# A change to a kernel

A Trainium2 kernel in raw Bass. Each change is traced through the code before it is run; then its result is given, and at the end why.

## The inputs

From the reference program:

~~~python
kernel_name = 'mk_prb_d2_jaxref_r8_a6f717'
~~~

The reference program's inputs, by name, type and shape:

~~~text
L0_attn_hidden_states: float32 [4, 512, 256]
L0_attn_Wq: float32 [256, 256]
L0_attn_Wk: float32 [256, 256]
L0_attn_Wv: float32 [256, 256]
L0_attn_Wo: float32 [256, 256]
L0_attn_gate: float32 [1, 16, 1, 1]
L0_ffn_gate_w: float32 [8, 256]
L0_ffn_gate_proj: float32 [8, 176, 256]
L0_ffn_up_proj: float32 [8, 176, 256]
L0_ffn_down_proj: float32 [8, 256, 176]
L1_attn_log_decay: float32 [16]
L1_attn_Wq: float32 [256, 256]
L1_attn_Wk: float32 [256, 256]
L1_attn_Wv: float32 [256, 256]
L1_attn_Wo: float32 [256, 256]
L1_attn_Wg1: float32 [256, 16]
L1_attn_Wg2: float32 [16, 256]
L1_attn_norm_w: float32 [256]
L1_ffn_w_router: float32 [256, 8]
L1_ffn_w_gate: float32 [8, 256, 512]
L1_ffn_w_up: float32 [8, 256, 512]
L1_ffn_w_down: float32 [8, 512, 256]
~~~

## The kernel

This version passes the check below. Parts that the changes do not touch are left out, as marked.

~~~python
from contextlib import ExitStack
import concourse.bass as bass
from concourse import mybir
F32 = mybir.dt.float32
F32R = mybir.dt.float32r
BF16 = mybir.dt.bfloat16
U32 = mybir.dt.uint32
I32 = mybir.dt.int32
ALU = mybir.AluOpType
ACT = mybir.ActivationFunctionType
AX_X = mybir.AxisListType.X
P = 128
BATCHES = 4
SEQ = 512
TOK = BATCHES * SEQ
TILES = SEQ // P
D = 256
KT = D // P
HEADS = 16
HD = D // HEADS
HG = 4
GROUPS = HEADS // HG
HH = HEADS // KT
EPS = 1e-5
E = 8
# ... lines 26 to 40 left out
def three(nc, out, pairs, last=True, start=True):
    n = len(pairs)
    for i, (ah, al, bh, bl) in enumerate(pairs):
        nc.tensor.matmul(out, ah, bh, start=start and i == 0, stop=False, skip_group_check=True)
        nc.tensor.matmul(out, ah, bl, start=False, stop=False, skip_group_check=True)
        mm = nc.tensor.matmul(out, al, bh, start=False, stop=last and i == n - 1, skip_group_check=True)
    return mm
# ... lines 48 to 55 left out
class Norm:
# ... lines 57 to 62 left out
        self.vare_done, self.rstd_done, self.xn_done = sem("ln_vare"), sem("ln_rstd"), sem("ln_xn")
# ... lines 64 to 70 left out
    def rows(self, xacc, b, t):
        return xacc[:, bass.ds(b * TILES + t, 1), :].rearrange("p a d -> p (a d)")
    def moments(self, dve, b, xacc):
        nc = self.nc
        for t in range(TILES):
            last = nc.vector.bn_stats(self.stats[:, t, :], self.rows(xacc, b, t))
# ... lines 77 to 98 left out
        self.copied, self.top_done, self.gap_done = sem("rt_copied"), sem("rt_top"), sem("rt_gap")
        self.exp_done, self.step, self.comb_done = sem("rt_exp"), sem("rt_step"), sem("rt_comb")
# ... lines 101 to 167 left out
def layer0_front(nc, io, scratch, keep):
    with ExitStack() as ctx:
        def sb(name, shape, dt=F32):
            return ctx.enter_context(nc.sbuf_tensor("a_" + name, shape, dt))
# ... lines 172 to 174 left out
        ident, cos, sin, = sb("ident", [P, P]), sb("cos", [P, SEQ]), sb("sin", [P, SEQ])
        headmask = sb("headmask", [P, MW])
        wqk = [sb(f"wqk{i}", [P, KT, 2 * D], F32R) for i in range(2)]
# ... lines 178 to 182 left out
        norm, routing = Norm(nc, sb, sem), Routing(nc, sb, sem)
        xn = sb("xn", [P, TILES, D])
        kf = xn
        xT = [sb(f"xT{i}", [P, KT, SEQ], F32R) for i in range(2)]
# ... lines 187 to 197 left out
        psG = ctx.enter_context(nc.psum_tensor("a_psG", [P, 4, SEQ], F32))
# ... lines 199 to 203 left out
        ones, xT_ps, xhi, xlo, xf_hi, xf_lo = (sem(n) for n in ("ones", "xT_ps", "xhi", "xlo", "xf_hi", "xf_lo"))
        logits_ps, combT_ps, cT_copied, qk_ps, v_ps, v_copied, kfT_ps, kf_copied, memory_ps, memory_copied = (
# ... lines 206 to 214 left out
        pieces = []
# ... lines 216 to 227 left out
        def last_use(j, slots):
            j, batch = j % FT0, j // FT0 * FT0
            last = j - slots if j >= slots else max(m for m in range(FT0) if m % slots == j % slots) - FT0
            return max(batch + last + 1, 0)
        def loop(eng, run):
            with eng.Fori(0, BATCHES - 1) as b:
                run(b, False)
            run(BATCHES - 1, True)
# ... lines 236 to 311 left out
        def _(pool):
# ... lines 313 to 320 left out
                def step(n):
                    half = slice(KT * i, KT * (i + 1))
                    pool.wait_ge(part_done[0], 2 * n + i + 1)
                    pool.wait_ge(features, 2 * n + i + 1)
                    nc.gpsimd.tensor_tensor(qk[:, half, :], qk[:, half, :], parts[0][:, half, :],
                                            ALU.subtract).then_inc(rest_done, 1)
                return step
            def third(i):
                def step(n):
                    half = slice(KT * i, KT * (i + 1))
                    pool.wait_ge(part_done[1], 2 * n + i + 1)
                    pool.wait_ge(parts_stored, 48 * n)
                    nc.gpsimd.tensor_tensor(parts[2][:, half, :], qk[:, half, :], parts[1][:, half, :],
                                            ALU.subtract).then_inc(part_done[2], 1)
# ... lines 335 to 338 left out
            steps = {(0, 0): (power,), (8, 0): (rest(0),), (9, 0): (third(0), rest(1)), (10, 0): (third(1),)}
# ... lines 340 to 349 left out
        def _(act):
# ... lines 351 to 370 left out
                def step(n):
                    half = slice(KT * i, KT * (i + 1))
                    act.wait_ge(min_done, 2 * n + i + 1)
                    nc.scalar.activation(rot[:, half, :], rot[:, half, :], ACT.Exp).then_inc(exp_done, 1)
                return step
            def first(i):
                def step(n):
                    half = slice(KT * i, KT * (i + 1))
                    act.wait_ge(rotated, 2 * n + i + 1)
                    act.wait_ge(parts_stored, 48 * n)
                    nc.scalar.activation(parts[0][:, half, :], qk[:, half, :], ACT.Copy).then_inc(part_done[0], 1)
                return step
            def second(i):
                def step(n):
                    half = slice(KT * i, KT * (i + 1))
                    act.wait_ge(rest_done, 2 * n + i + 1)
                    nc.scalar.activation(parts[1][:, half, :], qk[:, half, :], ACT.Copy).then_inc(part_done[1], 1)
                return step
# ... lines 389 to 404 left out
            steps = {(2, 0): (copy_xT,), (3, 1): (gap_exp,), (6, 1): (exp_part(0), first(0)), (7, 1): (exp_part(1),),
# ... lines 406 to 414 left out
        def _(dve):
# ... lines 416 to 446 left out
                def step(n):
                    dve.wait_ge(qk_ps, 2 * n + i + 1)
                    dve.wait_ge(qf_stored, 16 * n)
                    dve.wait_ge(kfT_ps, n)
                    dve.wait_ge(part_done[2], 2 * n)
                    for h in range(KT):
                        nc.vector.tensor_tensor(qk[:, 2 * i + h, :], psT[:, h, :], cos[:, :], ALU.mult)
                        nc.vector.tensor_tensor(rot[:, 2 * i + h, :], psT[:, 1 - h, :], sin[:, :],
                                                ALU.mult).then_inc(sined, 1)
                    dve.wait_ge(sined, 4 * n + 2 * i + 2)
                    nc.vector.tensor_tensor(qk[:, 2 * i, :], qk[:, 2 * i, :], rot[:, 2 * i, :], ALU.subtract)
                    nc.vector.tensor_tensor(qk[:, 2 * i + 1, :], qk[:, 2 * i + 1, :], rot[:, 2 * i + 1, :],
                                            ALU.add).then_inc(rotated, 1)
                    dve.wait_ge(rotated, 2 * n + i + 1)
                    half = slice(KT * i, KT * (i + 1))
                    nc.vector.tensor_scalar(rot[:, half, :], qk[:, half, :], 0.0, None, ALU.min).then_inc(min_done, 1)
                return step
            def feature(i):
                def step(n):
                    half = slice(KT * i, KT * (i + 1))
                    dve.wait_ge(exp_done, 2 * n + i + 1)
                    nc.vector.scalar_tensor_tensor(rot[:, half, :], qk[:, half, :], 0.0, rot[:, half, :],
                                                   ALU.max, ALU.add).then_inc(features, 1)
                return step
            def copy_xTf(n):
                dve.wait_ge(gate_up_ps, FT0 * n)
                dve.wait_ge(xlo, n + 1)
                nc.vector.tensor_copy(xTf[1][:, :, :], xT[1][:, :, :].bitcast(F32)).then_inc(xf_lo, 1)
# ... lines 475 to 483 left out
            steps = {(0, 0): (moments,), (1, 0): (normalise,), (2, 0): (split_xT,), (3, 0): (route,), (4, 0): (route_weights,),
# ... lines 485 to 493 left out
            dve.wait_ge(x_in, 16 * (BATCHES - 1))
# ... lines 495 to 499 left out
        def _(pe):
# ... lines 501 to 521 left out
            def turn_x(n):
                pe.wait_ge(memory_copied, KT * n)
                pe.wait_ge(norm.xn_done, TILES * n + TILES)
                for t in range(TILES):
                    for k in range(KT):
                        mm = nc.tensor.transpose(psT[:, k, t * P:(t + 1) * P], xn[:, t, k * P:(k + 1) * P], ident[:, :])
                mm.then_inc(xT_ps, 1)
# ... lines 529 to 536 left out
            def turn_comb(n):
                pe.wait_ge(routing.comb_done, n + 1)
                for t in range(TILES):
                    mm = nc.tensor.transpose(psT[0:E, 1, t * P:(t + 1) * P], comb[:, t, :], ident[:, :])
                mm.then_inc(combT_ps, 1)
            def project_qk(i):
                def step(n):
                    if i == 0:
                        pe.wait_ge(routing.copied, n + 1)
                        pe.wait_ge(cT_copied, n + 1)
                    else:
                        pe.wait_ge(sined, 4 * n + 2)
                    for m in range(KT):
                        c = slice((KT * i + m) * P, (KT * i + m + 1) * P)
                        mm = three(nc, psT[:, m, :], [(wqk[0][:, k, c], wqk[1][:, k, c], xT[0][:, k, :], xT[1][:, k, :])
                                                      for k in range(KT)])
                    mm.then_inc(qk_ps, 1)
                return step
            def project_v(n):
# ... lines 556 to 560 left out
                mm.then_inc(v_ps, 1)
# ... lines 562 to 569 left out
            def memorise(n):
                pe.wait_ge(kf_copied, n + 1)
                for k in range(KT):
                    for t in range(TILES):
                        mm = nc.tensor.matmul(psT[:, 0, MW * k:MW * (k + 1)], kf[:, t, k * P:(k + 1) * P],
                                              v32[:, t, HH * k:HH * (k + 1), 0:HD + 1], start=t == 0, stop=t == TILES - 1,
                                              skip_group_check=True)
                mm.then_inc(memory_ps, 1)
            steps = {(1, 1): (turn_x,), (2, 1): (logits,), (4, 1): (turn_comb,), (5, 1): (project_qk(0),),
                     (6, 1): (project_qk(1),), (7, 1): (project_v,), (8, 1): (turn_kf,), (9, 1): (memorise,)}
            at_first = dict(steps)
# ... lines 581 to 587 left out
            def run(b, last):
                for t in tiles(b, last, tile, steps):
                    down(b, t)
            loop(pe, run)
RW = E + HD
PSLOTS = 2
def middle(nc, io, scratch, keep):
    with ExitStack() as ctx:
        def sb(name, shape, dt=F32):
            return ctx.enter_context(nc.sbuf_tensor("b_" + name, shape, dt))
# ... lines 598 to 603 left out
        ident, identb = sb("ident", [P, P]), sb("identb", [P, P], BF16)
        qst = [sb(f"qst{g}", [STACKM, HG, SEQ], BF16) for g in range(GROUPS)]
        kst = [sb(f"kst{g}", [STACKM, HG, SEQ], BF16) for g in range(GROUPS)]
        vst = [sb(f"vst{g}", [P, TILES, HG * VW]) for g in range(GROUPS)]
        probs = [sb(f"probs{k}", [P, HG, SEQ]) for k in range(PSLOTS)]
        negmax = [sb(f"negmax{i}", [P, TILES, HG]) for i in range(2)]
        nmparts = [sb(f"nmparts{i}", [P, TILES, 2, HG], BF16) for i in range(2)]
        nmT = [sb(f"nmT{i}", [2 * HG, SEQ], BF16) for i in range(2)]
        outT = sb("outT", [P, GROUPS, SEQ])
        norm, routing = Norm(nc, sb, sem), Routing(nc, sb, sem)
        sel = sb("sel", [P, HG * (HD + 1)])
        gates = sb("gates", [P, 2, HEADS])
        after, before = sb("after", [P, P]), sb("before", [P, 1])
# ... lines 617 to 619 left out
        wo, wg2 = sb("wo", [P, KT, D]), sb("wg2", [HD, D])
        rqk, rkv = outT[:, 0:KT, :], outT[:, KT:2 * KT, :]
        rr = sb("rr", [P, KT, RW])
        wqk = [sb(f"wqk{i}", [P, KT, 2 * D], F32R) for i in range(2)]
        wkv = [sb(f"wkv{i}", [P, KT, 2 * D], F32R) for i in range(2)]
        wr = [sb(f"wr{i}", [P, KT, RW], F32R) for i in range(2)]
        qf = sb("qf", [P, KT, SEQ])
        scale, both = sb("scale", [P, 2, HEADS]), sb("both", [P, 2, D])
        combined = sb("combined", [P, TILES, D])
        xn = combined
        combT = sb("combT", [P, KT, SEQ])
        kk = combT[:, :, :].rearrange("p k (t n) -> p (k t) n", n=D)
        xT = [sb(f"xT{i}", [P, KT, SEQ], F32R) for i in range(2)]
# ... lines 633 to 635 left out
        low, lowT, sg = sb("low", [P, TILES, HD]), sb("lowT", [HD, SEQ]), sb("sg", [P, TILES, D])
# ... lines 637 to 641 left out
        psX = ctx.enter_context(nc.psum_tensor("b_psX", [P, 2, SEQ], F32))
        ident_in, ones, identb_done = sem("ident_in"), sem("ones"), sem("identb")
        stack_in, max_in, max_out = sems("stack_in", GROUPS), sems("max_in", GROUPS), sem("max_out")
        scores_ready, scores_used = sem("scores_ready"), sems("scores_used", 2)
        probs_used = sem("probs_used")
        rows_ready, rows_used = sem("rows_ready"), sems("rows_used", 2)
        negmax_hi, negmax_parts = sem("negmax_hi"), sem("negmax_parts")
        nmT_ready, nmT_copied, out_copied = sem("nmT_ready"), sem("nmT_copied"), sem("out_copied")
        consts_in, weights_in, w_hi, w_lo, tables, masked, g_done, omg_done, padded = (
            sem(n) for n in ("consts_in", "weights_in", "w_hi", "w_lo", "tables", "masked", "g_done", "omg_done", "padded"))
        qf_in, heads_ps, recips, scaled, terms, combined_done = (
            sem(n) for n in ("qf_in", "heads_ps", "recips", "scaled", "terms", "combined"))
        combT_ps, combT_done, y_ps, residual_done, xT_ps, xhi, xlo = (
            sem(n) for n in ("combT_ps", "combT_done", "y_ps", "residual", "xT_ps", "xhi", "xlo"))
        xn_stored = keep["xn_stored"]
        half_ps, half_done, rest_done, qd_done, kd_done = (
            sem(n) for n in ("half_ps", "half", "rest", "qd", "kd"))
        part_done = sems("part", 3)
        part_stored, stored = keep["part_stored"], keep["stored"]
        low_ps, low_done, lowT_ps, lowT_done, gate_ps, gate_done, kk_ps, kk_done, v_ps, v_done = (
            sem(n) for n in ("low_ps", "low", "lowT_ps", "lowT", "gate_ps", "gate", "kk_ps", "kk", "v_ps", "v"))
        LOADED = 16 * (2 * len(Q_PARTS) + 1)
        CONSTS, WEIGHTS = 8 * 16, 8 * 16
# ... lines 665 to 674 stand in the diff
                batch(b + 1, b, False)
# ... lines 676 to 682 stand in the diff
            return psM if alone(n) else psX
        block = ctx.enter_context(nc.Block())
        @block.sync
        def _(sp):
            def load(b, g):
                for op, dst, order in ((0, qst, Q_PARTS), (1, kst, K_PARTS)):
                    for i, part in enumerate(order):
                        row = (g % 2) * HG * HD
                        src = scratch["parts"][b, part, KT * op + g // 2, row:row + HG * HD, :]
                        sp.dma_start(dst[g][i * HD:(i + 1) * HD, :, :],
                                     src.rearrange("(h d) t -> d h t", d=HD)).then_inc(stack_in[g], 16)
                sp.dma_start(vst[g][:, :, :], scratch["v"][b, :, g * HG * VW:(g + 1) * HG * VW]
                             .rearrange("(t p) n -> p t n", p=P)).then_inc(stack_in[g], 16)
            def send_max(n, g, i, before=None):
                sp.wait_ge(nmT_copied, n)
                if before is not None:
                    sp.wait_ge(max_in[(g - 1) % GROUPS], before)
                sp.dma_start(scratch["max"], nmT[i][:, :]).then_inc(max_out, 16)
                sp.wait_ge(max_out, 16 * n)
                sp.dma_start(qst[g][STACK:STACKM, :, :],
                             scratch["max"].rearrange("(a h) t -> a h t", a=2)).then_inc(max_in[g], 16)
            load(0, 0)
            sp.dma_start(ident[:, :], io["ident"]).then_inc(ident_in, 16)
            load(0, 1)
            for dst, src in ((sel[:, :], io["sel17"]), (after[:, :], io["after"]), (rel[:, :], io["rel"]), (causal[:, :], io["causal"]),
# ... lines 708 to 711 left out
            routing.load(sp, io)
            for dst, src in ((rqk[:, :, 0:D], "Wq1"), (rqk[:, :, D:2 * D], "Wk1"), (rkv[:, :, 0:D], "Wk1"),
                             (rkv[:, :, D:2 * D], "Wv1"), (rr[:, :, 0:E], "router1"), (rr[:, :, E:RW], "Wg1"),
                             (wo[:, :, :], "Wo0")):
                sp.dma_start(dst, io[src].rearrange("(k p) n -> p k n", p=P)).then_inc(weights_in, 16)
            sp.dma_start(wg2[:, :], io["Wg2"]).then_inc(weights_in, 16)
# ... lines 718 to 720 left out
            def attend(b, g, last, beside):
                if not (last and g == GROUPS - 1):
                    send_max(GROUPS * b + g + 2, (g + 1) % GROUPS, (g + 1) % 2, 16 * b + 16)
                if g == 1:
                    sp.wait_ge(heads_ps, TILES * b)
                    sp.dma_start(qf[:, :, :], scratch["qf"][b].rearrange("k p n -> p k n")).then_inc(qf_in, 16)
                for k in range(TILES - 1):
                    beside(k)
                if not last:
                    sp.wait_ge(probs_used, TILES * (GROUPS * b + g + 1))
                    load(b + 1, g)
                beside(TILES - 1)
# ... lines 733 to 739 left out
            def store_xn(n):
                sp.wait_ge(norm.xn_done, TILES * n + TILES)
                sp.dma_start(scratch["xn1"][n].rearrange("(t p) d -> p t d", p=P), xn[:, :, :]).then_inc(xn_stored, 16)
            def store_gate(n):
                sp.wait_ge(gate_done, n + 1)
# ... lines 745 to 755 left out
            loop(sp, attend, {SLOTS - 8: (store_xn,), SLOTS - 4: (store_q,), SLOTS - 3: (store_gate,), SLOTS - 1: (store,)})
            sp.wait_ge(stored, STORES * BATCHES)
            sp.wait_ge(part_stored, PARTS * 2 * BATCHES)
            sp.wait_ge(xn_stored, 16 * BATCHES)
        @block.gpsimd
        def _(pool):
            def attend(b, g, last, beside):
                for k in range(TILES):
                    beside(k)
            def combine(t):
                def step(n):
                    pool.wait_ge(terms, TILES * n + t + 1)
                    if t == 0:
                        pool.wait_ge(xn_stored, 16 * n)
                    nc.gpsimd.tensor_tensor(combined[:, t, :], both[:, 0, :], both[:, 1, :], ALU.add).then_inc(combined_done, 1)
                return step
            def decay_q(n):
                pool.wait_ge(half_done, 2 * n + 1)
# ... lines 774 to 780 left out
                def step(n):
                    pool.wait_ge(part_done[0], 2 * n + i + 1)
                    if i == 0:
                        pool.wait_ge(qd_done, n + 1)
                    nc.gpsimd.tensor_tensor(half[:, :, :], half[:, :, :], parts[0][:, :, :], ALU.subtract).then_inc(rest_done, 1)
# ... lines 786 to 791 left out
            pool.wait_ge(ones, GROUPS)
            norm.setup(pool)
            nc.gpsimd.memset(v32[:, :, :, HD:VW], 0.0).then_inc(padded, 1)
# ... lines 795 to 803 left out
        def _(act):
            def attend(b, g, last, beside):
                for k in range(TILES):
                    G = GROUPS * b + g
                    if k >= PSLOTS:
                        act.wait_ge(probs_used, TILES * G + k - PSLOTS + 1)
                    else:
                        act.wait_ge(probs_used, TILES * G)
                    for h in range(HG):
                        act.wait_ge(scores_ready, HG * (TILES * G + k) + h + 1)
                        nc.scalar.activation(probs[k % PSLOTS][:, h, :], psE[h % 2][:, :], ACT.Exp,
                                             scale=float(HD) ** -0.5).then_inc(scores_used[h % 2], 1)
                    beside(k)
            def copy_combT(n):
                act.wait_ge(combT_ps, n + 1)
                act.wait_ge(kd_done, n)
                nc.scalar.activation(combT[:, :, :], psX[:, :, :], ACT.Copy).then_inc(combT_done, 1)
            def copy_xT(n):
                act.wait_ge(xT_ps, n + 1)
                nc.scalar.activation(xT[0][:, :, :], psX[:, :, :], ACT.Copy).then_inc(xhi, 1)
            def silu_half(i):
                def step(n):
                    act.wait_ge(half_ps, 2 * n + i + 1)
                    act.wait_ge(part_done[2], 2 * n + i)
                    nc.scalar.activation(half[:, :, :], psX[:, :, :], ACT.Silu).then_inc(half_done, 1)
                return step
            def first_part(n):
                act.wait_ge(half_done, 2 * n + 1)
# ... lines 832 to 838 left out
            def gate(n):
                act.wait_ge(gate_ps, n + 1)
                act.wait_ge(stored, STORES * n)
                nc.scalar.activation(sg[:, :, :], second(n)[:, :, :].rearrange("p a (t n) -> p (a t) n", n=D),
                                     ACT.Sigmoid).then_inc(gate_done, 1)
            def silu_kk(n):
                act.wait_ge(kk_ps, n + 1)
                nc.scalar.activation(kk, psX[:, :, :].rearrange("p a (t n) -> p (a t) n", n=D), ACT.Silu).then_inc(kk_done, 1)
            def silu_v(n):
                act.wait_ge(v_ps, n + 1)
# ... lines 849 to 866 left out
        def _(dve):
            def reduce(n, i, t):
                for h in range(HG):
                    dve.wait_ge(rows_ready, 16 * n + HG * t + h + 1)
# ... lines 871 to 881 left out
            def attend(b, g, last, beside):
                G = GROUPS * b + g
                ahead = not (last and g >= GROUPS - 2)
                for t in range(TILES):
                    if ahead:
                        reduce(G + 2, g % 2, t)
                    if t == 0 and not (last and g == GROUPS - 1):
                        dve.wait_ge(max_out, 16 * G)
                        dve.wait_ge(nmT_ready, G + 2)
                        nc.vector.tensor_copy(nmT[(g + 1) % 2][:, :], psN[0:2 * HG, :]).then_inc(nmT_copied, 1)
                    beside(t)
                    if t == TILES - 1 and ahead:
                        split_max(G + 2, g % 2)
                dve.wait_ge(probs_used, TILES * (G + 1))
                if g == 0:
                    dve.wait_ge(heads_ps, TILES * b)
                nc.vector.tensor_copy(outT[:, g, :], psV[:, :]).then_inc(out_copied, 1)
            def weigh_terms(t):
                def step(n):
                    T = TILES * n + t + 1
                    dve.wait_ge(heads_ps, T)
                    dve.wait_ge(terms, T - 1)
                    sums = (second(n) if t % 2 else psX)[:, :, 0:HEADS * (HD + 1)].rearrange("p a (h w) -> p a h w", w=HD + 1)
                    nc.vector.reciprocal(scale[:, :, :], sums[:, :, :, HD]).then_inc(recips, 1)
                    dve.wait_ge(recips, T)
                    nc.vector.tensor_tensor(scale[:, :, :], scale[:, :, :], gates[:, :, :], ALU.mult).then_inc(scaled, 1)
                    dve.wait_ge(scaled, T)
                    dve.wait_ge(combined_done, T - 1)
                    nc.vector.tensor_tensor(both[:, :, :].rearrange("p a (h e) -> p a h e", e=HD), sums[:, :, :, 0:HD],
                                            scale[:, :, :].unsqueeze(3).to_broadcast((P, 2, HEADS, HD)), ALU.mult).then_inc(terms, 1)
                return step
            def residual(n):
                dve.wait_ge(y_ps, n + 1)
                x = xacc[:, bass.ds(n * TILES, TILES), :]
                nc.vector.tensor_tensor(x, psX[:, :, :].rearrange("p a (t n) -> p (a t) n", n=D), x, ALU.add).then_inc(residual_done, 1)
            def moments(n):
                dve.wait_ge(omg_done, 1)
                dve.wait_ge(residual_done, n + 1)
                norm.moments(dve, n, xacc)
            def normalise(n):
                norm.apply(dve, n, xacc, xn)
            def split_xT(n):
                dve.wait_ge(xhi, n + 1)
                nc.vector.tensor_tensor(xT[1][:, :, :], psX[:, :, :], xT[0][:, :, :].bitcast(F32), ALU.subtract).then_inc(xlo, 1)
            def decay_k(n):
                dve.wait_ge(kk_done, n + 1)
                nc.vector.tensor_tensor(kd[:, :, :].rearrange("p t (h e) -> p t h e", e=HD),
                                        kk.rearrange("p t (h e) -> p t h e", e=HD),
                                        kdec[:, :].unsqueeze(1).unsqueeze(3).to_broadcast((P, TILES, HEADS, HD)), ALU.mult).then_inc(kd_done, 1)
            def first_part(n):
                dve.wait_ge(half_done, 2 * n + 2)
# ... lines 933 to 940 left out
            def copy_low(n):
                small = second(n)[:, 0, 0:TILES * RW].rearrange("p (t n) -> p t n", n=RW)
                dve.wait_ge(low_ps, n + 1)
                nc.vector.tensor_copy(low[:, :, :], small[:, :, E:RW]).then_inc(low_done, 1)
                routing.choose_pair(dve, n, small[:, :, 0:E], hot)
            def copy_lowT(n):
                dve.wait_ge(lowT_ps, n + 1)
                nc.vector.tensor_copy(lowT[:, :], second(n)[0:HD, 1, :]).then_inc(lowT_done, 1)
            def route_weights(n):
                routing.weigh_pair(dve, n, wts)
            dve.wait_ge(ident_in, 16)
            nc.vector.tensor_copy(identb[:, :], ident[:, :]).then_inc(identb_done, 1)
# ... lines 953 to 955 left out
            for t in range(TILES):
                reduce(1, 1, t)
                if t == 0:
                    dve.wait_ge(nmT_ready, 1)
                    nc.vector.tensor_copy(nmT[0][:, :], psN[0:2 * HG, :]).then_inc(nmT_copied, 1)
# ... lines 961 to 966 left out
            loop(dve, attend, {0: (weigh_terms(0),), 1: (weigh_terms(1),), 2: (weigh_terms(2),), 3: (weigh_terms(3),), 5: (residual,), 6: (moments,),
# ... lines 968 to 970 left out
        def _(pe):
            def rows(n, g, t, b, heads):
                if t == 0 and heads[0] == 0:
                    pe.wait_ge(stack_in[g], LOADED * (b + 1))
                for h in heads:
                    pe.wait_ge(rows_used[h % 2], 8 * n + 2 * t + h // 2)
                    nc.tensor.matmul(psM[:, h % 2, :], qst[g][0:STACK, h, t * P:(t + 1) * P], kst[g][0:STACK, h, :],
                                     start=True, stop=True).then_inc(rows_ready, 1)
            def turn_max(n, i):
                pe.wait_ge(negmax_parts, n + 1)
                pe.wait_ge(nmT_copied, n)
                for t in range(TILES):
                    mm = nc.tensor.transpose(psN[0:2 * HG, t * P:(t + 1) * P],
                                             nmparts[i][:, t, :, :].rearrange("p a h -> p (a h)"), identb[:, :])
                mm.then_inc(nmT_ready, 1)
            def attend(b, g, last, beside):
                G = GROUPS * b + g
                pe.wait_ge(max_in[g], 16 * b + 16)
                def scores(k, heads):
                    for h in heads:
                        pe.wait_ge(scores_used[h % 2], 2 * (TILES * G + k) + h // 2)
                        nc.tensor.matmul(psE[h % 2][:, :], kst[g][0:STACKM, h, k * P:(k + 1) * P],
                                         qst[g][0:STACKM, h, :], start=True, stop=True).then_inc(scores_ready, 1)
                def values(k):
                    for used in scores_used:
                        pe.wait_ge(used, 2 * (TILES * G + k + 1))
                    if k == 0:
                        pe.wait_ge(out_copied, G)
                    for h in range(HG):
                        mm = nc.tensor.matmul(psV[VW * h:VW * (h + 1), :], vst[g][:, k, VW * h:VW * (h + 1)],
                                              probs[k % PSLOTS][:, h, :], start=k == 0, stop=k == TILES - 1,
                                              tile_position=(0, VW * h), skip_group_check=True)
                    mm.then_inc(probs_used, 1)
# ... lines 1004 to 1116 stand in the diff
            pe.wait_ge(identb_done, 1)
            for t in range(TILES):
                rows(1, 1, t, 0, range(HG))
                if t == 0:
                    turn_max(0, 0)
            pe.wait_ge(ones, GROUPS)
            def ready():
                pe.wait_ge(consts_in, CONSTS)
                pe.wait_ge(weights_in, WEIGHTS)
                pe.wait_ge(w_lo, 3)
# ... lines 1127 to 1133 stand in the diff
LSTEPS = 10
XSLOTS = 4
YSLOTS = 3
PAIRS = 2 * TOK // P
WCOLS = KT * H1 * 2 + HT1 * D
def main_order():
    steps = [(n, s) for n in range(CHUNKS) for s in range(LSTEPS)]
    first, tail = 2 * LSTEPS, LSTEPS + 4
    order = [("light", *step) for step in steps[:6]]
    order.append(("rank", 0, 0))
    order += [("light", *step) for step in steps[6:14]]
    order.append(("invert", 0, 0))
    order += [("light", *step) for step in steps[14:first]]
    rest = steps[first:]
    order += [("turn", 0, 0), ("turn", 1, 0), ("gate", 0, 0), ("up", 0, 0), ("turn", 2, 0)]
    slots, used, given = BLOCKS * 5, 0, 0
    for b in range(BLOCKS):
        for kind, n in (("gate", b + 1), ("turn_h", b), ("up", b + 1), ("down", b), ("turn", b + 3)):
            if n < BLOCKS:
                order.append((kind, n, 0))
# ... lines 1154 to 1159 left out
def layer1_main(nc, io, scratch, keep, out):
    with ExitStack() as ctx:
        def sb(name, shape, dt=F32):
            return ctx.enter_context(nc.sbuf_tensor("d_" + name, shape, dt))
        def ps(name, shape):
            return ctx.enter_context(nc.psum_tensor("d_" + name, shape, F32))
# ... lines 1166 to 1174 left out
        xT = [sb(f"xT{i}", [P, KT, P]) for i in range(2)]
# ... lines 1176 to 1179 left out
        causal, after, before = sb("causal", [P, P]), sb("after", [P, P]), sb("before", [P, 1])
# ... lines 1181 to 1193 left out
        ident, sel, blockmask = sb("ident", [P, P]), sb("sel", [P, HG * HD]), sb("blockmask", [P, P])
        normw, neghalf, wo = sb("normw", [P, D]), sb("neghalf", [P, HEADS]), sb("wo", [P, KT, D])
# ... lines 1196 to 1198 left out
        probs = [sb(f"probs{g}", [P, HG * CH]) for g in range(GROUPS)]
        headsT = sb("headsT", [P, GROUPS * CH])
# ... lines 1201 to 1203 left out
        psG, psU, psH, psY, psX, psR = (ps(n, [P, SEQ]) for n in ("psG", "psU", "psH", "psY", "psX", "psR"))
        ps0, ps1 = (ps(f"ps{i}", [P, SEQ]) for i in range(2))
        consts_in, w_in, w_ready = sem("consts"), sems("w_in", E), sem("w_ready")
        onesb_set, cast, rank_ps, routed, rows_done, invert_ps = (
            sem(n) for n in ("onesb", "cast", "rank_ps", "routed", "rows", "invert_ps"))
        take_done, put_done, expert_done = sem("take"), sem("put"), sem("expert")
        gathered, put_out = sems("gathered", XSLOTS), sems("put_out", YSLOTS)
        x_ps, xT_done, gate_ps, silu_done, up_ps, mult_done, h_ps, hT_done, y_ps, y_done = (
            sem(n) for n in ("x_ps", "xT", "gate_ps", "silu", "up_ps", "mult", "h_ps", "hT", "y_ps", "y"))
        neghalf_set = sem("neghalf")
        chunk_in, gated = sems("chunk_in", 2), sems("gated", 2)
        scores_ps, probs_done, probs_used = sems("scores_ps", GROUPS), sems("probs", GROUPS), sem("probs_used")
# ... lines 1216 to 1219 left out
        back_in, half_added, added, stored = sems("back_in", BATCHES), sem("half_added"), sem("added"), sem("stored")
# ... lines 1221 to 1233 left out
        def _(sp):
# ... lines 1235 to 1242 left out
            def load_chunk(n):
# ... lines 1244 to 1246 left out
                for op, dst, parts in ((0, qst, Q_PARTS), (1, kst, K_PARTS)):
                    for i, part in enumerate(parts):
                        sp.dma_start(dst[s][i * HD:(i + 1) * HD, :, :],
                                     scratch["parts1"][b, part, KT * op:KT * (op + 1), :, t]
                                     .rearrange("k (h d) t -> d (k h) t", d=HD)).then_inc(chunk_in[s], 16)
# ... lines 1252 to 1286 left out
            sp.wait_ge(stored, 16 * BATCHES)
# ... lines 1288 to 1317 left out
        def _(act):
            def gate(b, _):
                act.wait_ge(gate_ps, b + 1)
# ... lines 1321 to 1323 left out
            def turn_h(b, _):
                act.wait_ge(h_ps, b + 1)
                if b >= 2:
                    act.wait_ge(y_ps, b - 1)
# ... lines 1328 to 1345 left out
        def _(dve):
# ... lines 1347 to 1447 left out
            def gate_out(n):
# ... lines 1449 to 1451 left out
                if 0 < c < NC - 1:
                    dve.wait_ge(update_done, updates_before(n) + 1)
                    dve.wait_ge(state_done, states_before(n))
                    for k in range(KT):
                        last = nc.vector.scalar_tensor_tensor(state[:, k, :], state[:, k, :], cdec[:, k:k + 1], update[:, k, :],
# ... lines 1457 to 1488 left out
            for b in range(BATCHES):
                dve.wait_ge(back_in[b], 32)
                for i in range(2):
                    if i:
                        dve.wait_ge(half_added, b + 1)
                    for t in range(TILES):
                        n = b * TILES + t
                        last = nc.vector.scalar_tensor_tensor(xacc[:, n, :], w[:, b, (i * TILES + t) * D:(i * TILES + t + 1) * D],
# ... lines 1497 to 1499 left out
        def _(pe):
# ... lines 1501 to 1563 left out
            def scores(n, g):
                s = n % 2
                if g == 0:
                    pe.wait_ge(chunk_in[s], CHUNK_IN * (n // 2 + 1))
                    pe.wait_ge(o_done, n)
                elif g == 1:
                    pe.wait_ge(normT_done, n)
                else:
                    pe.wait_ge(probs_done[g - 2], n + 1)
                for i in range(HG):
                    mm = nc.tensor.matmul((ps1 if g % 2 else ps0)[:, i * CH:(i + 1) * CH], kst[s][:, HG * g + i, :],
                                          qst[s][:, HG * g + i, :], start=True, stop=True, skip_group_check=True)
                mm.then_inc(scores_ps[g], 1)
# ... lines 1577 to 1637 left out
def two_layers(nc, io, out):
    with ExitStack() as ctx:
        def sb(name, shape, dt=F32):
            return ctx.enter_context(nc.sbuf_tensor(name, shape, dt))
# ... lines 1642 to 1658 left out
        with ExitStack() as inner:
# ... lines 1660 to 1667 left out
            keep["cdec"] = inner.enter_context(nc.sbuf_tensor("cdec", [P, KT], F32))
# ... lines 1669 to 1671 left out
def constants():
# ... lines 1673 to 1681 left out
    sel = np.zeros((128, 4, 17), np.float32)
# ... lines 1683 to 1689 left out
    c['after'] = np.tile((p + 1).astype(np.float32), (128, 1))
# ... lines 1691 to 1725 left out
~~~

## The check

Each version is built for the chip and then run in the instruction-level simulator with its race detector on. The run must end, and the outputs must be finite and agree with the reference within bounds. A version can fail by a data race, a semaphore race, a deadlock, NaN or inf, wrong values, a read of memory that it has not written, or a refusal by the build. The simulator fills memory that was never written with NaN and refuses most reads of bytes that still belong to an earlier tile.

## Change 1, to the kernel above

~~~diff
--- before.py
+++ after.py
@@ -665,10 +665,10 @@
         TABLES = HEADS + KT + 2
         STORES, PARTS = 16 * STORES1, 16 * PARTS1
         SLOTS = GROUPS * TILES
-        def loop(eng, attend, steps, ready=lambda: None):
+        def loop(eng, attend, steps, ready=lambda: None, pieces=((),)):
             def batch(b, beside, last):
                 for g in range(GROUPS):
-                    attend(b, g, last, lambda k: [step(beside) for step in steps.get(TILES * g + k, ()) if beside is not None])
+                    attend(b, g, last, lambda k, *piece: [step(beside, *piece) for step in steps.get(TILES * g + k, ()) if beside is not None])
             batch(0, None, False)
             ready()
             with eng.Fori(0, BATCHES - 2) as b:
@@ -676,7 +676,8 @@
             batch(BATCHES - 1, BATCHES - 2, True)
             for slot in sorted(steps):
                 for step in steps[slot]:
-                    step(BATCHES - 1)
+                    for piece in pieces:
+                        step(BATCHES - 1, *piece)
         def alone(n):
             return isinstance(n, int) and n == BATCHES - 1
         def second(n):
@@ -1004,113 +1005,121 @@
                 for k in range(TILES):
                     ahead = not (last and g >= GROUPS - 2)
                     next_rows = G + 2, (g + 2) % GROUPS, k, b if g < 2 else b + 1
-                    scores(k, (0, 1))
-                    if k == 1 and not (last and g == GROUPS - 1):
-                        turn_max(G + 1, (g + 1) % 2)
-                    if ahead:
-                        rows(*next_rows, (0, 1))
-                    if k:
-                        values(k - 1)
-                    scores(k, (2, 3))
-                    beside(k)
-                    if ahead:
-                        rows(*next_rows, (2, 3))
+                    for h in range(HG):
+                        scores(k, (h,))
+                        if ahead:
+                            rows(*next_rows, (h,))
+                        beside(k, h)
+                        if h == 1:
+                            if k == 1 and not (last and g == GROUPS - 1):
+                                turn_max(G + 1, (g + 1) % 2)
+                            if k:
+                                values(k - 1)
                 values(TILES - 1)
             def heads(t):
-                def step(n):
-                    if t == 0:
+                def step(n, piece):
+                    if piece == 0 and t == 0:
                         pe.wait_ge(out_copied, GROUPS * (n + 1))
                         pe.wait_ge(qf_in, 16 * n + 16)
                         pe.wait_ge(v_done, n)
-                    elif not alone(n):
+                    elif piece == 0 and not alone(n):
                         pe.wait_ge(terms, TILES * n + t)
-                    elif t == 1:
+                    elif piece == 0 and t == 1:
                         for used in rows_used:
                             pe.wait_ge(used, 2 * TILES * GROUPS * BATCHES)
-                    else:
+                    elif piece == 0:
                         pe.wait_ge(terms, TILES * n + t - 1)
                     ps = second(n) if t % 2 else psX
                     c, w = slice(t * P, (t + 1) * P), HG * (HD + 1)
-                    for g in range(GROUPS):
-                        nc.tensor.matmul(ps[:, 0, g * w:(g + 1) * w], outT[:, g, c], sel[:, :], start=True, stop=True,
-                                         skip_group_check=True)
-                    for k in range(KT):
+                    if piece < 2:
+                        for g in (2 * piece, 2 * piece + 1):
+                            nc.tensor.matmul(ps[:, 0, g * w:(g + 1) * w], outT[:, g, c], sel[:, :], start=True, stop=True,
+                                             skip_group_check=True)
+                    else:
+                        k = piece - 2
                         mm = nc.tensor.matmul(ps[:, 1, MW * k:MW * (k + 1)], qf[:, k, c],
                                               mem[:, bass.ds(n * KT + k, 1), :].rearrange("p a n -> p (a n)"),
                                               start=True, stop=True, skip_group_check=True)
-                    mm.then_inc(heads_ps, 1)
+                        if k == KT - 1:
+                            mm.then_inc(heads_ps, 1)
                 return step
-            def turn_combined(n):
-                pe.wait_ge(combined_done, TILES * n + TILES)
-                for t in range(TILES):
-                    for k in range(KT):
-                        mm = nc.tensor.transpose(psX[:, k, t * P:(t + 1) * P], combined[:, t, k * P:(k + 1) * P], ident[:, :])
-                mm.then_inc(combT_ps, 1)
-            def project_out(n):
-                pe.wait_ge(combT_done, n + 1)
-                for t in range(TILES):
-                    for k in range(KT):
-                        mm = nc.tensor.matmul(psX[:, t // 2, t % 2 * D:(t % 2 + 1) * D], combT[:, k, t * P:(t + 1) * P], wo[:, k, :],
-                                              start=k == 0, stop=k == KT - 1, skip_group_check=True)
-                mm.then_inc(y_ps, 1)
-            def turn_x(n):
-                pe.wait_ge(norm.xn_done, TILES * n + TILES)
-                for t in range(TILES):
-                    for k in range(KT):
-                        mm = nc.tensor.transpose(psX[:, k, t * P:(t + 1) * P], xn[:, t, k * P:(k + 1) * P], ident[:, :])
-                mm.then_inc(xT_ps, 1)
+            def turn_combined(n, t):
+                if t == 0:
+                    pe.wait_ge(combined_done, TILES * n + TILES)
+                for k in range(KT):
+                    mm = nc.tensor.transpose(psX[:, k, t * P:(t + 1) * P], combined[:, t, k * P:(k + 1) * P], ident[:, :])
+                if t == TILES - 1:
+                    mm.then_inc(combT_ps, 1)
+            def project_out(n, t):
+                if t == 0:
+                    pe.wait_ge(combT_done, n + 1)
+                for k in range(KT):
+                    mm = nc.tensor.matmul(psX[:, t // 2, t % 2 * D:(t % 2 + 1) * D], combT[:, k, t * P:(t + 1) * P], wo[:, k, :],
+                                          start=k == 0, stop=k == KT - 1, skip_group_check=True)
+                if t == TILES - 1:
+                    mm.then_inc(y_ps, 1)
+            def turn_x(n, t):
+                if t == 0:
+                    pe.wait_ge(norm.xn_done, TILES * n + TILES)
+                for k in range(KT):
+                    mm = nc.tensor.transpose(psX[:, k, t * P:(t + 1) * P], xn[:, t, k * P:(k + 1) * P], ident[:, :])
+                if t == TILES - 1:
+                    mm.then_inc(xT_ps, 1)
             def project_half(i):
-                def step(n):
-                    if i == 0:
+                def step(n, piece):
+                    if piece == 0 and i == 0:
                         pe.wait_ge(xlo, n + 1)
-                    elif not alone(n):
+                    elif piece == 0 and not alone(n):
                         pe.wait_ge(lowT_done, n + 1)
                         pe.wait_ge(routing.copied, n + 1)
-                    else:
+                    elif piece == 0:
                         pe.wait_ge(half_done, 2 * n + 1)
-                    for m in range(KT):
-                        c = slice((KT * i + m) * P, (KT * i + m + 1) * P)
-                        mm = three(nc, psX[:, m, :], [(wqk[0][:, k, c], wqk[1][:, k, c], xT[0][:, k, :], xT[1][:, k, :])
-                                                      for k in range(KT)])
-                    mm.then_inc(half_ps, 1)
+                    m, k = piece // KT, piece % KT
+                    c = slice((KT * i + m) * P, (KT * i + m + 1) * P)
+                    mm = three(nc, psX[:, m, :], [(wqk[0][:, k, c], wqk[1][:, k, c], xT[0][:, k, :], xT[1][:, k, :])],
+                               start=k == 0, last=k == KT - 1)
+                    if piece == KT * KT - 1:
+                        mm.then_inc(half_ps, 1)
                 return step
-            def logits_low(n):
-                if not alone(n):
+            def logits_low(n, t):
+                if t == 0 and not alone(n):
                     pe.wait_ge(half_done, 2 * n + 1)
-                for t in range(TILES):
+                c = slice(t * P, (t + 1) * P)
+                mm = three(nc, second(n)[:, 0, t * RW:(t + 1) * RW],
+                           [(xT[0][:, k, c], xT[1][:, k, c], wr[0][:, k, :], wr[1][:, k, :]) for k in range(KT)])
+                if t == TILES - 1:
+                    mm.then_inc(low_ps, 1)
+            def turn_low(n, t):
+                if t == 0:
+                    pe.wait_ge(low_done, n + 1)
+                mm = nc.tensor.transpose(second(n)[0:HD, 1, t * P:(t + 1) * P], low[:, t, :], ident[:, :])
+                if t == TILES - 1:
+                    mm.then_inc(lowT_ps, 1)
+            def project_gate(n, t):
+                if t == 0:
+                    pe.wait_ge(lowT_done, n + 1)
+                    pe.wait_ge(routing.copied, n + 1)
+                if t == 0 and not alone(n):
+                    pe.wait_ge(half_done, 2 * n + 2)
+                mm = nc.tensor.matmul(second(n)[:, t // 2, (t % 2) * D:(t % 2 + 1) * D], lowT[:, t * P:(t + 1) * P],
+                                      wg2[:, :], start=True, stop=True, skip_group_check=True)
+                if t == TILES - 1:
+                    mm.then_inc(gate_ps, 1)
+            def project_tokens(i, free, done):
+                def step(n, t):
+                    ps = second(n) if i else psX
+                    if t == 0 and not alone(n):
+                        pe.wait_ge(free, n + 1)
+                    elif t == 0 and i:
+                        pe.wait_ge(gate_done, n + 1)
+                    elif t == 0:
+                        pe.wait_ge(half_done, 2 * n + 2)
                     c = slice(t * P, (t + 1) * P)
-                    mm = three(nc, second(n)[:, 0, t * RW:(t + 1) * RW],
-                               [(xT[0][:, k, c], xT[1][:, k, c], wr[0][:, k, :], wr[1][:, k, :]) for k in range(KT)])
-                mm.then_inc(low_ps, 1)
-            def turn_low(n):
-                pe.wait_ge(low_done, n + 1)
-                for t in range(TILES):
-                    mm = nc.tensor.transpose(second(n)[0:HD, 1, t * P:(t + 1) * P], low[:, t, :], ident[:, :])
-                mm.then_inc(lowT_ps, 1)
-            def project_gate(n):
-                pe.wait_ge(lowT_done, n + 1)
-                pe.wait_ge(routing.copied, n + 1)
-                if not alone(n):
-                    pe.wait_ge(half_done, 2 * n + 2)
-                for t in range(TILES):
-                    mm = nc.tensor.matmul(second(n)[:, t // 2, (t % 2) * D:(t % 2 + 1) * D], lowT[:, t * P:(t + 1) * P],
-                                          wg2[:, :], start=True, stop=True, skip_group_check=True)
-                mm.then_inc(gate_ps, 1)
-            def project_tokens(i, free, done):
-                def step(n):
-                    ps = second(n) if i else psX
-                    if not alone(n):
-                        pe.wait_ge(free, n + 1)
-                    elif i:
-                        pe.wait_ge(gate_done, n + 1)
-                    else:
-                        pe.wait_ge(half_done, 2 * n + 2)
-                    for t in range(TILES):
-                        c = slice(t * P, (t + 1) * P)
-                        mm = three(nc, ps[:, t // 2, (t % 2) * D:(t % 2 + 1) * D],
-                                   [(xT[0][:, k, c], xT[1][:, k, c], wkv[0][:, k, i * D:(i + 1) * D], wkv[1][:, k, i * D:(i + 1) * D])
-                                    for k in range(KT)])
-                    mm.then_inc(done, 1)
+                    mm = three(nc, ps[:, t // 2, (t % 2) * D:(t % 2 + 1) * D],
+                               [(xT[0][:, k, c], xT[1][:, k, c], wkv[0][:, k, i * D:(i + 1) * D], wkv[1][:, k, i * D:(i + 1) * D])
+                                for k in range(KT)])
+                    if t == TILES - 1:
+                        mm.then_inc(done, 1)
                 return step
             for t in range(TILES):
                 rows(0, 0, t, 0, range(HG))
@@ -1127,7 +1136,7 @@
             loop(pe, attend, {0: (heads(0),), 1: (heads(1),), 2: (heads(2),), 3: (heads(3),), 4: (turn_combined,), 5: (project_out,),
                               8: (turn_x,), 9: (project_half(0),), 10: (logits_low,), 11: (turn_low,), 12: (project_half(1),),
                               13: (project_gate,), 14: (project_tokens(0, gate_done, kk_ps),),
-                              15: (project_tokens(1, kk_done, v_ps),)}, ready)
+                              15: (project_tokens(1, kk_done, v_ps),)}, ready, tuple((piece,) for piece in range(HG)))
 NC = SEQ // CH
 CHUNKS = BATCHES * NC
 UPDATES = NC - 1
~~~

### Trace

1. The diff, hunk by hunk.
   - `loop` gains `pieces=((),)`. The `beside` lambda takes `k, *piece`, and the tail calls each step once per piece.
   - PE `attend`: the order inside a tile k changes. It becomes, per head h, `scores(k,(h,))`, `rows(*next_rows,(h,))`, `beside(k,h)`. `turn_max` and `values(k-1)` move to after `beside(k,1)`. Touches psE, psM, psN, psV, `scores_ready`, `rows_ready`, `nmT_ready`, `probs_used`.
   - `heads`: split into four pieces (two groups each, then k=0, then k=1). Waits on piece 0, `heads_ps` on the last.
   - `turn_combined`, `project_out`, `turn_x`, `logits_low`, `turn_low`, `project_gate`, `project_tokens`: one token tile per piece.
   - `project_half`: piece gives m = piece // 2, k = piece % 2.
   - Last hunk: PE's `loop` is given `((0,),(1,),(2,),(3,))`.

2. Do the other engines still call steps correctly? They call `beside(k)`, so `*piece` is empty and `step(beside)` runs once. In the tail `pieces=((),)` gives one call. PE passes one piece in both places. This closes.

3. Do the split groups still accumulate properly? `project_half` piece 0 (m=0,k=0) uses start true, piece 1 (m=0,k=1) start false and stop true, then pieces 2 and 3 on `psX[:, 1, :]`. The bank order is sequential, and matmuls put between them go to psE, psM, psN or psV. The Trainium skill's PSUM page says `first_mm` clears bits only in the bank and quadrants written, so the partial sum in psX survives. `project_out` keeps k inside a piece. `heads` writes columns 0 to 4w by groups 0,1 then 2,3 and then bank 1, each with start and stop. Closed.

4. Do the per-head score and row calls keep their waits? `scores(k,(h,))` waits `scores_used[h % 2]` at 2*(4G+k)+h//2, per head as before. `rows` with `heads=(0,)` still meets `heads[0] == 0` for the `stack_in` wait at t=0. The head order 0..3 is unchanged, so the `rows_ready` counts 16n+4t+h+1 still match. Closed.

5. Can `values` now come too late for ScalarE? ACT tile k≥2 waits `probs_used` ≥ 4G+k-1, which needs `values(k-2)`, issued at tile k-1 after head 1. Scores of heads 2 and 3 at tile k need ACT's heads 0 and 1 of tile k, which need only that. For k=0, ACT waits `probs_used` ≥ 4G, met by `values(3)` at the end of the previous `attend`. This part does not stall by itself.

6. Batch 0 has `beside` None, so the lambda makes no calls. PE at k=1 does rows for heads 0 and 1, then `turn_max(G+1)`. Could the rows before `turn_max` block it? Rows t=1 head 0 waits `rows_used[0]` ≥ 8(G+2)+2, given by the DVE's `reduce(G+2, ., 0)`, which stands before the DVE's `nmT_ready` wait in t=0. So PE gets past and issues `turn_max`. Its own waits are `negmax_parts` ≥ G+2 (from the preamble or from `split_max` at the end of the previous DVE group) and `nmT_copied` ≥ G+1 (the previous group's copy). Batch 0 runs.

7. Now the position of `turn_max` against `beside`, with steps present. Old order at k=1: scores (0,1), `turn_max`, rows, values, scores (2,3), `beside(1)`. New order: head 0 work, `beside(1,0)`, head 1 work, `beside(1,1)`, and only then `turn_max`. Does any PE step at slot 4g+1 wait for something that the DVE does after `turn_max`?

8. DVE `attend`, t=0, has this order: `reduce(G + 2, g % 2, t)`; then `dve.wait_ge(max_out, 16 * G)` and `dve.wait_ge(nmT_ready, G + 2)`; then the copy to nmT; only then `beside(t)`. So the DVE's step in slot 4g runs after `nmT_ready` reaches G+2. Slot 0 of the DVE is `weigh_terms(0)`, whose last instruction increments `terms`.

9. Count `nmT_ready`. The prologue `turn_max(0, 0)` makes 1. Batch 0's `turn_max(G+1)` for G = 0..3 makes 5. The next increment, to 6, comes from `turn_max(5, 1)` in PE's `attend` with G=4, k=1.

10. First `Fori` trip: b=0, current batch 1, `beside` n = 0, G=4.
   - PE k=0: scores and rows, with `heads(0)` pieces 0 to 3. Piece 0 waits `out_copied` ≥ 4, which the DVE gives after batch 0's last group; piece 3 makes `heads_ps` 1.
   - PE k=1, h=0: `scores(1,(0,))`, `rows(6, 2, 1, 1, (0,))`, then `beside(1, 0)`, which is `heads(1)` piece 0. n is the loop variable, not an int, so `alone(n)` is false and the branch is `pe.wait_ge(terms, TILES * n + t)`, that is `terms` ≥ 1.
   - DVE t=0: `reduce(6, 0, 0)` finishes on PE's four row products of k=0; `max_out` ≥ 64 is met by earlier sends; then `nmT_ready` ≥ 6 with the value at 5.
   - `terms` becomes 1 only in `weigh_terms(0)`, behind that wait. `nmT_ready` becomes 6 only in `turn_max(5, 1)`, behind PE's wait on `terms`.

11. Is there another way out? `terms` is incremented only in `weigh_terms` and `nmT_ready` only in `turn_max`. The `heads(0)` result alone does not free the DVE, because its `beside(0)` stands after the nmT wait in program order. An instruction stream that waits holds everything after it, as each engine has its own program counter in the overview page of the skill. The cycle is PE (terms) → DVE (`nmT_ready`) → PE, independent of timing. In the old order `turn_max` came before `heads(1)`, so the cycle was absent.

12. Other slots of the form 4g+1: slot 5 is `project_out`, waiting on `combT_done` from ACT; slot 9 is `project_half(0)`, waiting on `xlo` from the DVE's `split_xT`, whose slot number is in the lines left out; slot 13 is `project_gate`, waiting on DVE and ACT products, also with unseen slots. These are reached later than slot 1, so they do not alter the finding.

13. Weighing: no wrong address, operand or accumulation appears in the split pieces, and no earlier unordered access stands in batch 0. The wait cycle at G=4, k=1 is met on every schedule, in the first trip of the loop. The forecast is that the version stops with PE waiting on `terms` and VectorE on `nmT_ready`.

Verdict before the run: it deadlocks (chance of passing: 3 in 100).

### Result

The version deadlocked.

~~~text
DeadlockException: Deadlock detected!
simulate(): machine quiescent with 27 timeline(s) still parked — deadlock:
  Core 0: PE waits for DVE, DVE waits for PE.
  The program has branches, so an instruction said to be still to come may never run.
  Core 0: PE is stuck at I-4899 (Matmult, kernel.py:1036): b_terms (Sem153) is 0 and must be >= 1. DVE I-3583 (TensorTensor, kernel.py:911) would add 1, but comes 6 instructions after I-3571, where DVE is stuck; 11 more instructions would add to it.
  Core 
~~~

## Trying a fix

Step 10 already found this fault: `heads(1)` piece 0 holds PE on `b_terms` (Sem153), 0 where 1 is needed. The message names VectorE's I-3583 as six instructions behind its stop at I-3571; the `Core` line after it is cut. `turn_max` must precede `beside(k, 0)`, which also protects slots 5, 9 and 13.

~~~diff
--- before.py
+++ after.py
@@ -1010,10 +1010,9 @@
                         if ahead:
                             rows(*next_rows, (h,))
+                        if h == 0 and k == 1 and not (last and g == GROUPS - 1):
+                            turn_max(G + 1, (g + 1) % 2)
                         beside(k, h)
-                        if h == 1:
-                            if k == 1 and not (last and g == GROUPS - 1):
-                                turn_max(G + 1, (g + 1) % 2)
-                            if k:
-                                values(k - 1)
+                        if h == 1 and k:
+                            values(k - 1)
                 values(TILES - 1)
             def heads(t):
~~~

At G=4, `turn_max(5, 1)` needs only the previous group's `negmax_parts` and `nmT_copied`, so `nmT_ready` reaches 6 before PE waits on `terms`. Counts and operands stay unchanged. The remaining risk is a ScalarE product made in the same slot as the PE step that needs it: `beside(k, 0)` now precedes three heads' scores. The omitted step table likely puts those products one slot earlier, so a pass is favoured. Chance of passing: 85 in 100.

The patched version passed the check.

The pass confirms that the wait cycle is gone and that no second fault shows in the simulator; the patched version was not run on a chip. The patch cures the fault and keeps the pieces, the per-head order and the later `values(k - 1)`. "also protects slots 5, 9 and 13" and the forecast's slot order both guess at left-out step tables. No run tests whether those slots would close the same cycle with `turn_max` left where change 1 put it.

## Why change 1 failed

The rule comes from the code: two in-order streams deadlock when each holds, behind its own wait, the increment that the other awaits. Before the change `turn_max` stood ahead of `beside(k)`, so PE had signalled VectorE before it waited on VectorE's step. Batch 0 escapes because `beside` is None. A chip (not run) would hang too; the Trainium skill's page on debugging hangs names unsatisfiable semaphore waits as a cause.

The trace in hindsight. The verdict was right. Steps 8 to 11 decided it and hold. The message confirms the PE side and the cycle between PE and DVE; it does not print the semaphore on which DVE waits, which follows from the code.

Step 12 left the unseen slot numbers open, and step 10's `max_out` count rests partly on left-out prologue lines. The patched version shows that, with `turn_max` moved, neither leaves a deadlock in the simulator, and that the split pieces of step 3 give right values there.

To carry over. When steps are interleaved more finely into an engine's stream, check each moved signalling instruction against the waits now placed ahead of it: whether the awaited engine must first receive that very signal.
